# A change to a kernel

A Trainium2 kernel in Tile. Each change is traced through the code before it is run; then its result is given, and at the end why.

## The kernel

This version passes the check below. Parts that the changes do not touch are left out, as marked.

~~~python
import math
from contextlib import ExitStack
import numpy as np
import concourse.bass as bass
import concourse.tile as tile
from concourse import mybir
from concourse.bass import ts
from concourse._compat import with_exitstack
F32 = mybir.dt.float32
I32 = mybir.dt.int32
AF = mybir.ActivationFunctionType
ALU = mybir.AluOpType
AX = mybir.AxisListType
P = 128
B = 2
S = 1024
NT = B * S
NTC = NT // P
CPB = S // P
E = 256
KC = E // P
NBLK = NT // 512
BC = 512 // P
EPS = 1e-5
HD = 16
KV = 8
SLOT = 32
NQT = 4
HS = 24
INTER = 688
LUT = 16
F0 = [(i * P, min(P, INTER - i * P)) for i in range((INTER + P - 1) // P)]
NF0 = len(F0)
WLUT = 2 * KC * INTER + NF0 * E
NLEV = 7
NE = 8
EI = 176
EXP_CH = NE * EI
SH_CH = 2 * EI
MOE_CH = EXP_CH + SH_CH
F1 = [(i * P, min(P, MOE_CH - i * P)) for i in range((MOE_CH + P - 1) // P)]
NF1 = len(F1)
NFE = EXP_CH // P
C_ID, C_SEL, C_LEV, C_ST = 0, P, 2 * P, 2 * P + 8 * P
C_PRIO = C_ST + P
C_ALL = C_PRIO + NE
def attention(nc, tc, xs, xnT, s_sb, wlut, ident, epst, wqkv_d, rope_d, lut_d, idx_d, wo_d):
    with ExitStack() as st:
        att = st.enter_context(tc.tile_pool(name="att", bufs=1))
        att2 = st.enter_context(tc.tile_pool(name="att2", bufs=2))
        psum = bass.MemoryType.PSUM
        one = st.enter_context(tc.tile_pool(name="one", bufs=3, space=psum))
        two = st.enter_context(tc.tile_pool(name="two", bufs=2, space=psum))
        ctxp = st.enter_context(tc.tile_pool(name="ctxp", bufs=1, space=psum))
        st.enter_context(tc.manual_schedule())
        def bank(name):
            return one.tile([P, 512], F32, tag="one", name=name)
        wqkv = att.tile([P, KC, 512], F32, name="wqkv")
        nc.scalar.dma_start(wqkv, wqkv_d)
        rope = att.tile([P, 2, CPB, 8], F32, name="rope")
        nc.scalar.dma_start(rope, rope_d)
        lut = att.tile([P, LUT], F32, name="lut")
        nc.gpsimd.dma_start(lut, lut_d)
        wo = att.tile([P, KC, E], F32, name="wo")
        nc.gpsimd.dma_start(wo, wo_d)
        knat = []
        for k in range(4):
            kn = att.tile([P, KV, SLOT], F32, name=f"knat{k}")
# ... lines 69 to 72 left out
        for b in range(B):
            qns.append(att.tile([P, NQT, CPB, 4, SLOT], F32, name=f"qn{b}"))
            kTs.append(att.tile([P, 2, S], F32, name=f"kT{b}"))
        vpad = att.tile([P, NTC, KV, SLOT], F32, name="vpad")
# ... lines 77 to 83 left out
        def stats(b):
            mv = att.tile([P, CPB, 2], F32, name=f"mv_a{b}")
            for c in range(CPB):
                bst = att2.tile([P, 6], F32, tag="bst", name=f"bst_a{b}_{c}", bufs=4)
                nc.vector.bn_stats(bst, xs[:, b * CPB + c, :])
                nc.vector.bn_aggr(mv[:, c, :], bst)
            rstd = att.tile([P, CPB], F32, name=f"rstd_a{b}")
            nc.scalar.activation(rstd, mv[:, :, 1], AF.Sqrt, bias=epst)
            nc.vector.reciprocal(rstd, rstd)
            mvs.append(mv)
            rstds.append(rstd)
        xns, rots = {}, {}
        def norm(b, c):
            t = b * CPB + c
            xn = att2.tile([P, E], F32, tag="xn", name=f"xn0_{t}", bufs=4)
            nc.vector.tensor_scalar(
                xn, xs[:, t, :], mvs[b][:, c, 0:1], rstds[b][:, c : c + 1], ALU.subtract, ALU.mult
            )
            xns[t] = xn
        def turn_x(b, c):
            t = b * CPB + c
            ps = bank(f"xnTp_{t}")
            for kc in range(KC):
                for k in range(2):
                    nc.tensor.transpose(
                        ps[:, (2 * kc + k) * P : (2 * kc + k + 1) * P], xns[t + k][:, ts(kc, P)], ident
                    )
            nc.scalar.copy(
                xnT[:, :, t * P : (t + 2) * P], ps.rearrange("p (k s) -> p k s", k=KC)
            )
        def qkv(b, c):
# ... lines 115 to 121 left out
            cs = att2.tile([P, 2, HS, 8], F32, tag="cs", name=f"cs_{t}", bufs=1)
            sn = att2.tile([P, 2, HS, 8], F32, tag="sn", name=f"sn_{t}", bufs=1)
# ... lines 124 to 138 left out
                def heads(a):
                    return a if dst is kn else a.rearrange("p (t i) d -> p t i d", i=4)
# ... lines 141 to 146 left out
        def turn_k(b, c):
            pk = bank(f"kTp_{b}_{c}")
            pkv = pk.rearrange("p (j k s) -> p j k s", j=2, k=2)
            for j in range(2):
                for k in range(2):
                    nc.tensor.transpose(
                        pkv[:, j, k, :], knat[(c + k) % 4][:, ts(j, 4), :], ident
                    )
            nc.scalar.copy(
                kTs[b][:, :, c * P : (c + 2) * P], pk.rearrange("p (j s) -> p j s", j=2)
            )
        LSTEP = WLUT // 8
        codes = {}
        def decode(piece, j):
            at = slice(piece * LSTEP, (piece + 1) * LSTEP)
            if j == 0:
                codes[piece] = att2.tile([P, LSTEP], I32, tag="idx", name=f"idx_{piece}")
                nc.sync.dma_start(codes[piece], idx_d[:, at])
            dst = wlut[:, at]
            if j:
                dst = att2.tile([P, LSTEP], F32, tag="pick", name=f"pick_{piece}_{j}")
# ... lines 168 to 172 left out
        GROUPS = B * NQT
        UNITS = 16 * GROUPS
        qTs, tops, es, cxs, cts, ctxs = {}, {}, {}, {}, {}, {}
        def turn_q(g, h, tag):
            b, T = divmod(g, NQT)
            ps = bank(f"{tag}p_{g}_{h}")
            for c in range(BC):
                nc.tensor.transpose(ps[:, ts(c, P)], qns[b][:, T, BC * h + c], ident)
            qT = att2.tile([P, 512], F32, tag=tag, name=f"{tag}_{g}_{h}")
            nc.scalar.copy(qT, ps)
            qTs[tag, g, h] = qT
        def largest(n, pair):
# ... lines 185 to 187 left out
            if half == 0 and pair == 0:
                tops[g, c] = att2.tile([P, 2, 4], F32, tag="top", name=f"top_{g}_{c}", bufs=4)
            ps = two.tile([P, 2, 512], F32, tag="two", name=f"mx_{n}_{pair}")
# ... lines 191 to 209 left out
        def weigh(n, i):
            g, u = divmod(n, 16)
            b, T = divmod(g, NQT)
            h, c = divmod(u, 8)
            at = slice(SLOT * i, SLOT * (i + 1))
            ps = bank(f"sc_{n}_{i}")
            nc.tensor.matmul(
                ps, kTs[b][at, T // 2, ts(c, P)], qTs["qTb", g, h][at, :], start=True, stop=True
            )
            e = att2.tile([P, 512], F32, tag="e", name=f"e_{n}_{i}", bufs=13)
            nc.scalar.activation(e, ps, AF.Exp, scale=1.0 / math.sqrt(E))
            es[n, i] = e
        def gather(n):
# ... lines 223 to 227 left out
            if c == 0:
                cxs[g, h] = ctxp.tile([P, 512], F32, tag="cx", name=f"cx_{g}_{h}")
# ... lines 230 to 237 left out
            if c == CPB - 1:
                ct = att2.tile([P, 512], F32, tag="ct", name=f"ct_{g}_{h}", bufs=1)
                nc.scalar.copy(ct, cxs.pop((g, h)))
                cts[g, h] = ct
        def divide(g, h):
            b, T = divmod(g, NQT)
            if b not in ctxs:
                ctxs[b] = att.tile([P, CPB, E], F32, tag="ctx", name=f"ctx_{b}")
# ... lines 246 to 250 left out
            rd = att2.tile([P, BC, 4, 1], F32, tag="rd", name=f"rd_{g}_{h}")
# ... lines 252 to 258 left out
        def project(b, c):
# ... lines 260 to 263 left out
            cT = att2.tile([P, KC, P], F32, tag="cT", name=f"cT_{t}")
# ... lines 265 to 271 left out
        AHEAD = 12
# ... lines 273 to 302 left out
        for n in range(0, UNITS + 2, 2):
            on = n < UNITS
            a, m = n, n + AHEAD
            ahead = m < UNITS
            def top(k, pair):
                if ahead:
                    largest(m + k, pair)
            def wt(k, i):
                if on:
                    weigh(a + k, i)
# ... lines 313 to 370 left out
):
    nc = tc.nc
    pers = ctx.enter_context(tc.tile_pool(name="pers", bufs=1))
    def bank2(name):
        return big.tile([P, 2, 512], F32, tag="big", name=name)
    def bank1(name):
        return acc.tile([P, 512], F32, tag="acc", name=name)
    xs = pers.tile([P, NTC, E], F32, name="xs")
    x_v = x_d.rearrange("(c p) e -> p c e", p=P)
    for n in range(NBLK):
        nc.sync.dma_start(xs[:, ts(n, BC), :], x_v[:, ts(n, BC), :])
    cst = pers.tile([P, C_ALL], F32, name="cst")
    nc.gpsimd.dma_start(cst, cst_d)
    ident = cst[:, C_ID : C_ID + P]
    densel = cst[:, C_SEL : C_SEL + P]
    levels = cst[:, C_LEV : C_LEV + 8 * P]
    after = cst[:, C_ST : C_ST + P]
    prio = cst[:, C_PRIO : C_PRIO + NE]
    epst = pers.tile([P, 1], F32, name="epst")
    nc.vector.memset(epst, EPS)
    onet = pers.tile([P, 1], F32, name="onet")
    nc.vector.memset(onet, 1.0)
    xnT = pers.tile([P, KC, NT], F32, name="xnT")
    s_sb = pers.tile([P, NTC, E], F32, name="s_sb")
    small = ctx.enter_context(tc.tile_pool(name="small", bufs=2))
    def row_stats(mv, src, name):
        st = small.tile([P, 6], F32, tag="bst", name=f"bst_{name}", bufs=4)
        nc.vector.bn_stats(st, src)
        nc.vector.bn_aggr(mv, st)
    def inv_std(mv, n, name):
        sd = small.tile([P, NTC], F32, tag="sd", name=f"sd_{name}")
        nc.scalar.activation(sd[:, :n], mv[:, :n, 1], AF.Sqrt, bias=epst)
        rstd = small.tile([P, NTC], F32, tag="rstd", name=f"rstd_{name}")
        nc.vector.reciprocal(rstd[:, :n], sd[:, :n])
        return rstd
    def norm_stats(rows, name):
        mv = small.tile([P, NTC, 2], F32, tag="mv", name=f"mv_{name}")
        for k, src in enumerate(rows):
            row_stats(mv[:, k, :], src, f"{name}_{k}")
        return mv, inv_std(mv, len(rows), name)
    def normalize(out, src, mv, rstd, k):
        nc.vector.tensor_scalar(
            out, src, mv[:, k, 0:1], rstd[:, k : k + 1], ALU.subtract, ALU.mult
        )
    def transpose_block(srcs, name):
        ps = bank2(name)
        for kc in range(KC):
            for k, s in enumerate(srcs):
                nc.tensor.transpose(ps[:, kc, ts(k, P)], s[:, ts(kc, P)], ident)
        return ps
    with tc.tile_pool(name="ffw", bufs=1) as ffw:
        wlut = ffw.tile([P, WLUT], F32, name="wlut")
# ... lines 423 to 428 left out
        big = ctx.enter_context(tc.tile_pool(name="big", bufs=3, space=bass.MemoryType.PSUM))
        acc = ctx.enter_context(tc.tile_pool(name="acc", bufs=2, space=bass.MemoryType.PSUM))
        with tc.tile_pool(name="ff0", bufs=2) as ff0:
            for n in range(NBLK):
                hT = ff0.tile([P, NF0, 512], F32, tag="hT", name=f"h0_{n}")
                for f, (lo, sz) in enumerate(F0):
# ... lines 435 to 444 left out
                    sg = ff0.tile([P, 512], F32, tag="sg", name=f"sg0_{n}_{f}")
                    nc.scalar.activation(sg[:sz], ps[:sz, 0, :], AF.Silu)
                    nc.vector.tensor_tensor(hT[:sz, f, :], sg[:sz], ps[:sz, 1, :], ALU.mult)
                for k in range(BC):
# ... lines 449 to 458 left out
                    g = ff0.tile([P, E], F32, tag="g", name=f"g0_{t}")
                    nc.scalar.activation(g, po[:, 0:E], AF.Silu)
                    sgt = ff0.tile([P, E], F32, tag="sgt", name=f"sgt0_{t}")
                    nc.gpsimd.tensor_tensor(sgt, s_sb[:, t, :], g, ALU.mult)
                    nc.gpsimd.tensor_tensor(xs[:, t, :], xs[:, t, :], sgt, ALU.add)
    moe = ctx.enter_context(tc.tile_pool(name="moe", bufs=1))
    wg1 = moe.tile([P, KC, MOE_CH], F32, name="wg1")
    wu1 = moe.tile([P, KC, MOE_CH], F32, name="wu1")
    esel = moe.tile([NE, EXP_CH], F32, name="esel")
    comb = moe.tile([P, NTC, NE], F32, name="comb")
    with tc.tile_pool(name="rec", bufs=1) as rec, tc.tile_pool(name="rec2", bufs=2) as rec2:
        gate = rec.tile([P, KC, NE], F32, name="gate")
        nc.sync.dma_start(gate, gate_d)
        gb = rec.tile([P, 2, KC], F32, name="gb")
        nc.sync.dma_start(gb, gb_d)
        w1 = rec.tile([P, KC, 6, E], F32, name="w1")
        nc.sync.dma_start(w1, w1_d)
        bw = rec.tile([P, E], F32, name="bw")
        nc.sync.dma_start(bw, bw_d)
        msk = rec.tile([P, NLEV, P], I32, name="msk")
        nc.sync.dma_start(msk, msk_d)
        nc.sync.dma_start(wg1, wg_d)
        nc.sync.dma_start(wu1, wu_d)
        nc.sync.dma_start(esel, esel_d)
        def normed(t, name):
            xn = rec2.tile([P, E], F32, tag="xn", name=name, bufs=4)
            normalize(xn, xs[:, t, :], mva, ra, t)
            return xn
        mva, ra = norm_stats([xs[:, t, :] for t in range(NTC)], "b")
        mvb = small.tile([P, NTC, 2], F32, tag="mvb", name="mvb", bufs=1)
# ... lines 489 to 506 left out
        RS = [P, NTC, NE]
        def wide(ap):
            return ap.unsqueeze(2).to_broadcast(RS)
        def rt(name, shape=RS):
            return rec.tile(shape, F32, name=name)
        prow = prio.unsqueeze(1).to_broadcast(RS)
        lg, mx, sm, pr = rt("lg"), rt("mx", [P, NTC]), rt("sm", [P, NTC]), rt("pr")
# ... lines 514 to 523 left out
        for k in range(2):
# ... lines 525 to 530 left out
            if k == 0:
                nc.vector.scalar_tensor_tensor(left, hot, -2.0, pr, ALU.mult, ALU.add)
                src = left
            tops.append(m)
            hots.append(hot)
        den = rt("den", [P, NTC])
        nc.vector.tensor_tensor(den, tops[0], tops[1], ALU.add)
        nc.vector.tensor_scalar(den, den, 1e-20, None, ALU.add)
        nc.vector.reciprocal(den, den)
        nc.vector.tensor_tensor(hots[0], hots[0], hots[1], ALU.add)
        nc.vector.tensor_tensor(pr, pr, hots[0], ALU.mult)
        nc.vector.tensor_tensor(comb, pr, wide(den), ALU.mult)
        def block(n):
            rows, tcs = [], list(range(n * BC, (n + 1) * BC))
            for t in tcs:
                xn = normed(t, f"xn1b_{t}")
                x2 = rec2.tile([P, E], F32, tag="x2", name=f"x2_{t}", bufs=4)
                normalize(x2, xn, mvb, rb, t)
                rows.append(x2)
            ps = transpose_block(rows, f"x2Tp_{n}")
            x2T = rec.tile([P, KC, 512], F32, tag="x2T", name=f"x2T_{n}")
            for kc in range(KC):
                nc.vector.tensor_scalar(
                    x2T[:, kc, :],
                    ps[:, kc, :],
                    gb[:, 0, kc : kc + 1],
                    gb[:, 1, kc : kc + 1],
                    ALU.mult,
                    ALU.add,
                )
            def project_T(which, name):
                pp = bank2(name)
                for m in range(KC):
                    for kc in range(KC):
                        nc.tensor.matmul(
                            pp[:, m, :],
                            w1[:, kc, which, ts(m, P)],
                            x2T[:, kc, :],
                            start=(kc == 0),
                            stop=(kc == KC - 1),
                        )
                return pp
            wxT = rec.tile([P, KC, 512], F32, tag="tmp", name=f"wxT_{n}")
            nc.vector.tensor_copy(wxT, project_T(0, f"wxp_{n}"))
            rT = rec2.tile([P, KC, 512], F32, tag="rT", name=f"rT_{n}")
            nc.scalar.activation(rT, project_T(1, f"rp_{n}"), AF.Sigmoid)
            kT = rec2.tile([P, KC, 512], F32, tag="kT1", name=f"kT1_{n}")
            nc.vector.tensor_copy(kT, project_T(2, f"kp_{n}"))
            kv = rec2.tile([P, BC, 2 * E], F32, tag="kv", name=f"kv_{n}")
            z = rec2.tile([P, BC, E], F32, tag="z", name=f"z_{n}")
            for k, t in enumerate(tcs):
                pp = bank2(f"kvz_{t}")
                for kc in range(KC):
                    nc.tensor.matmul(
                        pp[:, 0, :],
                        x2T[:, kc, ts(k, P)],
                        w1[:, kc, 2:4, :],
                        start=(kc == 0),
                        stop=(kc == KC - 1),
                    )
                for kc in range(KC):
                    nc.tensor.matmul(
                        pp[:, 1, 0:E],
                        wxT[:, kc, ts(k, P)],
                        w1[:, kc, 4, :],
                        start=(kc == 0),
                        stop=(kc == KC - 1),
                    )
                nc.scalar.copy(kv[:, k, :], pp[:, 0, :])
                nc.vector.tensor_tensor(z[:, k, :], pp[:, 1, 0:E], bw, ALU.add)
            az = rec.tile([P, BC, E], F32, tag="tmp", name=f"az_{n}")
            nc.vector.scalar_tensor_tensor(az, z, -1.0, z, ALU.mult, ALU.max)
            nc.scalar.activation(az, az, AF.Exp, scale=-1.0)
            nc.scalar.activation(az, az, AF.Ln, bias=onet)
            nc.vector.scalar_tensor_tensor(z, z, 0.0, az, ALU.max, ALU.add)
            return rT, kT, kv, z
        st, blocks = [], {}
        for b in range(B):
            s = rec.tile([P, 2, P], F32, name=f"state{b}")
            nc.gpsimd.memset(s, 0.0)
            st.append(s)
        for c in range(CPB):
            for b in range(B):
                t = b * CPB + c
                if c % BC == 0:
                    blocks[b] = block(t // BC)
                rT, kT1, kv, spl = blocks[b]
                k4 = c % BC
                tok = ts(k4, P)
                rdec, kdec, tot = [], [], []
                for m in range(2):
                    ps = bank2(f"dec_{t}_{m}")
                    for h in range(2):
                        nc.tensor.matmul(
                            ps[:, h, :],
                            spl[:, k4, ts(m, P)],
                            levels[:, ts(h, 512)],
                            start=True,
                            stop=True,
                        )
                    d = rec2.tile([P, 8, P], F32, tag=f"dec{m}", name=f"d_{t}_{m}")
                    nc.scalar.activation(
                        d, ps.rearrange("p h (l s) -> p (h l) s", s=P), AF.Exp, scale=-1.0
                    )
                    k = rec2.tile([P, NLEV, P], F32, tag=f"kdec{m}", name=f"k_{t}_{m}")
                    nc.gpsimd.tensor_tensor(
                        k,
                        d[:, 0:NLEV, :],
                        kT1[:, m : m + 1, tok].to_broadcast([P, NLEV, P]),
                        ALU.mult,
                    )
                    end = rec2.tile([P, 1], F32, tag=f"end{m}", name=f"end_{t}_{m}")
                    nc.gpsimd.tensor_copy(end, d[:, NLEV, P - 1 : P])
                    nc.vector.tensor_tensor(
                        d, d, rT[:, m : m + 1, tok].to_broadcast([P, 8, P]), ALU.mult
                    )
                    rdec.append(d)
                    kdec.append(k)
                    tot.append(end)
                pe = bank1(f"kend_{t}")
                nc.tensor.matmul(pe[:, 0:E], after, spl[:, k4, :], start=True, stop=True)
                kend = rec2.tile([P, E], F32, tag="kend", name=f"ke_{t}")
                nc.scalar.activation(kend, pe[:, 0:E], AF.Exp, scale=-1.0)
                nc.gpsimd.tensor_tensor(kend, kend, kv[:, k4, 0:E], ALU.mult)
                w = rec2.tile([P, 2, 2, P], F32, tag="w", name=f"w_{t}")
                for lp in range(4):
                    ps = bank2(f"lev_{t}_{lp}")
                    psv = ps.rearrange("p a (l m s) -> p a l m s", l=2, m=2)
                    for l2 in range(2):
                        lev = 2 * lp + l2 - 1
                        for m in range(2):
                            for par in range(2):
                                at = slice(64 * par, 64 * (par + 1))
                                if lev < 0:
                                    lhsT, rhs = kT1[at, m, tok], rT[at, m, tok]
                                else:
                                    lhsT, rhs = kdec[m][at, lev, :], rdec[m][at, lev, :]
                                nc.tensor.matmul(
                                    psv[:, par, l2, m, :], lhsT, rhs, start=True, stop=True
                                )
                    for l2 in range(2):
                        lev = 2 * lp + l2 - 1
                        if lev < 0:
                            nc.vector.tensor_tensor(
                                w,
                                psv[:, :, l2],
                                ident.unsqueeze(1).unsqueeze(1).to_broadcast([P, 2, 2, P]),
                                ALU.mult,
                            )
                        else:
                            nc.vector.copy_predicated(
                                w,
                                msk[:, lev, :].unsqueeze(1).unsqueeze(1).to_broadcast([P, 2, 2, P]),
                                psv[:, :, l2],
                            )
                py = bank2(f"y_{t}")
                for m in range(2):
                    nc.tensor.matmul(
                        py[:, m, 0:P], st[b][:, m, :], rdec[m][:, NLEV, :], start=True, stop=False
                    )
                    for par in range(2):
                        at = slice(64 * par, 64 * (par + 1))
                        lo = E + P * m + 64 * par
                        nc.tensor.matmul(
                            py[at, m, 0:P],
                            kv[:, k4, lo : lo + 64],
                            w[:, par, m, :],
                            start=False,
                            stop=True,
                        )
                yT = rec2.tile([P, 2, P], F32, tag="yT", name=f"yT_{t}")
                nc.scalar.copy(yT, py[:, :, 0:P])
                pu = bank1(f"up_{t}")
                for m in range(2):
                    nc.tensor.matmul(
                        pu[:, ts(m, P)],
                        kend[:, ts(m, P)],
                        kv[:, k4, E + P * m : E + P * (m + 1)],
                        start=True,
                        stop=True,
                    )
                for m in range(2):
                    for par in range(2):
                        at = slice(64 * par, 64 * (par + 1))
                        nc.vector.scalar_tensor_tensor(
                            st[b][at, m, at],
                            st[b][at, m, at],
                            tot[m][at],
                            pu[at, P * m + 64 * par : P * m + 64 * (par + 1)],
                            ALU.mult,
                            ALU.add,
                        )
                po = bank1(f"s1_{t}")
                for m in range(2):
                    nc.tensor.matmul(
                        po[:, 0:E], yT[:, m, :], w1[:, m, 5, :], start=(m == 0), stop=(m == 1)
                    )
                nc.scalar.copy(s_sb[:, t, :], po[:, 0:E])
    with tc.tile_pool(name="ff1", bufs=2) as ff1:
        out_v = out_d.rearrange("(c p) e -> p c e", p=P)
        wd1 = ff1.tile([P, NF1, E], F32, name="wd1", bufs=1)
        nc.sync.dma_start(wd1, wd_d)
        for n in range(NBLK):
            combT = ff1.tile([NE, 512], F32, tag="combT", name=f"combT_{n}")
            pc = bank1(f"combTp_{n}")
            for k in range(BC):
                nc.tensor.matmul(
                    pc[:NE, ts(k, P)], comb[:, n * BC + k, :], ident, start=True, stop=True
                )
            nc.vector.tensor_copy(combT, pc[:NE, :])
            hT = ff1.tile([P, NF1, 512], F32, tag="hT1", name=f"h1_{n}")
            for f, (lo, sz) in enumerate(F1):
# ... lines 743 to 752 left out
                sg = ff1.tile([P, 512], F32, tag="sg1", name=f"sg1_{n}_{f}")
# ... lines 754 to 765 left out
            for k in range(BC):
# ... lines 767 to 776 left out
                g = ff1.tile([P, E], F32, tag="g1", name=f"g1_{t}")
                nc.scalar.activation(g, po[:, 0:E], AF.Silu)
                nc.gpsimd.tensor_tensor(g, s_sb[:, t, :], g, ALU.mult)
                o = ff1.tile([P, E], F32, tag="o", name=f"o_{t}")
                nc.gpsimd.tensor_tensor(o, xs[:, t, :], g, ALU.add)
                nc.sync.dma_start(out_v[:, t, :], o)
def _chunks(w, n):
    return np.ascontiguousarray(w.reshape((n, P) + w.shape[1:]).swapaxes(0, 1))
def _qkv_rows():
    q = np.empty((2, 2 * KV, 8), np.int64)
    k = np.empty((2, KV, 8), np.int64)
    for half in range(2):
        for dd in range(8):
# ... lines 790 to 794 left out
            for h in range(KV):
                k[half, h, dd] = d * KV + h
    v = np.array([[d * KV + h for d in range(HD)] for h in range(KV)])
    return q, k, v
def _constants():
    f = np.float32
    pos = np.arange(S, dtype=f)
    freq = f(1.0) / np.power(f(10000.0), np.arange(0, 8, dtype=f) * f(2.0) / f(HD))
    ang = (pos[:, None] * freq[None, :]).astype(f)
    rope = np.stack([_chunks(np.cos(ang).astype(f), CPB), _chunks(np.sin(ang).astype(f), CPB)], 1)
    cst = np.zeros((P, C_ALL), f)
    cst[:, C_ID : C_ID + P] = np.eye(P, dtype=f)
    for m in range(P):
        cst[SLOT * (m // SLOT) + HD, C_SEL + m] = 1.0
    u = np.arange(P)[:, None]
    t = np.arange(P)[None, :]
    msk = np.zeros((P, NLEV, P), np.int32)
    for lev in range(NLEV):
        m = 1 << lev
        second = (t // m) % 2 == 1
        lo = np.where(second, (t // m) * m, t + 1)
        hi = np.where(second, t, (t // m + 1) * m - 1)
        cst[:, C_LEV + lev * P : C_LEV + (lev + 1) * P] = (u >= lo) & (u <= hi)
        msk[:, lev, :] = (u // (2 * m) == t // (2 * m)) & ((u // m) % 2 == 0) & second
    cst[:, C_LEV + NLEV * P : C_LEV + 8 * P] = u <= t
    cst[:, C_ST : C_ST + P] = u > t
    cst[:, C_PRIO:] = np.arange(NE, 0, -1)
    esel = np.zeros((NE, EXP_CH), f)
    esel[np.arange(EXP_CH) // EI, np.arange(EXP_CH)] = 1.0
    return rope, cst, esel, msk
def _arrays(i):
    rq, rk, rv = _qkv_rows()
    wq, wk, wv = i["L0_attn_W_Q"], i["L0_attn_W_K"], i["L0_attn_W_V"]
    qk = np.concatenate([wq[rq], wk[rk]], axis=1).reshape(384, E)
    wqkv = np.concatenate([qk, wv[rv].reshape(P, E)], axis=0).T
    rows = [
        ((4 * (T // 2) + s) * 2 + T % 2) * HD + d for T in range(NQT) for s in range(4) for d in range(HD)
    ]
    wo = _chunks(i["L0_attn_W_O"][:, rows].T, KC)
    down = np.zeros((NF0 * P, E), i["L0_ffn_down_idx"].dtype)
    down[:INTER] = i["L0_ffn_down_idx"].T
    idx = np.concatenate(
        [
            _chunks(i["L0_ffn_gate_idx"].T, KC).reshape(P, -1),
            _chunks(i["L0_ffn_up_idx"].T, KC).reshape(P, -1),
            _chunks(down, NF0).reshape(P, -1),
        ],
        axis=1,
    )
    w1 = np.stack([i[f"L1_attn_{n}"] for n in ("Wx", "Wr", "Wk", "Wv", "Ww", "Wout")], axis=1)
    gb = np.stack([i["L1_attn_gamma"].reshape(KC, P).T, i["L1_attn_beta"].reshape(KC, P).T], 1)
    def rows(experts, shared):
        return np.concatenate([i[experts].reshape(EXP_CH, E), i[shared]], axis=0).T
    wd = np.zeros((NF1 * P, E), np.float32)
    wd[:EXP_CH] = i["L1_ffn_expert_down"].transpose(0, 2, 1).reshape(EXP_CH, E)
    wd[EXP_CH:MOE_CH] = i["L1_ffn_shared_down"].T
    rope, cst, esel, msk = _constants()
    arrays = {
        "x": i["L0_attn_x"].reshape(NT, E),
        "wqkv": _chunks(wqkv, KC),
        "wo": wo,
        "rope": rope,
        "lut": np.broadcast_to(i["L0_ffn_lut"][None, :], (P, LUT)),
        "idx": idx,
        "w1": _chunks(w1, KC),
        "gb": gb,
        "bw": np.broadcast_to(i["L1_attn_bw"][None, :], (P, E)),
# ... lines 862 to 864 left out
        "wd": _chunks(wd, NF1),
        "cst": cst,
        "esel": esel,
        "msk": msk,
    }
    return {f"in_{n}": np.ascontiguousarray(a) for n, a in arrays.items()}
def kernel(**inputs):
    import concourse.bacc as bacc
# ... lines 873 to 875 left out
    args = [
        nc.dram_tensor(n, a.shape, mybir.dt.from_np(a.dtype), kind="ExternalInput").ap()
        for n, a in arrays.items()
    ]
    out = nc.dram_tensor("out_x", (NT, E), F32, kind="ExternalOutput").ap()
# ... lines 881 to 885 left out
~~~

## The check

Each version is built for the chip and then run in the instruction-level simulator with its race detector on. The run must end, and the outputs must be finite and agree with the reference within bounds. A version can fail by a data race, a semaphore race, a deadlock, NaN or inf, wrong values, a read of memory that it has not written, or a refusal by the build. The simulator fills memory that was never written with NaN and refuses most reads of bytes that still belong to an earlier tile. Tile gives a tile its slot at its first write; tiles of one tag take their slots in the order in which the code first writes them, while other ready work may be reordered; a deadlock over slots is found when the kernel is built.

## Change 1, to the kernel above

~~~diff
--- before.py
+++ after.py
@@ -33,6 +33,8 @@
 NF0 = len(F0)
 WLUT = 2 * KC * INTER + NF0 * E
 NLEV = 7
+HALF = P // 2
+NH = 64
 NE = 8
 EI = 176
 EXP_CH = NE * EI
@@ -41,8 +43,8 @@
 F1 = [(i * P, min(P, MOE_CH - i * P)) for i in range((MOE_CH + P - 1) // P)]
 NF1 = len(F1)
 NFE = EXP_CH // P
-C_ID, C_SEL, C_LEV, C_ST = 0, P, 2 * P, 2 * P + 8 * P
-C_PRIO = C_ST + P
+C_ID = 0
+C_PRIO = P
 C_ALL = C_PRIO + NE
 def attention(nc, tc, xs, xnT, s_sb, wlut, ident, epst, wqkv_d, rope_d, lut_d, idx_d, wo_d):
     with ExitStack() as st:
@@ -382,14 +384,9 @@
     cst = pers.tile([P, C_ALL], F32, name="cst")
     nc.gpsimd.dma_start(cst, cst_d)
     ident = cst[:, C_ID : C_ID + P]
-    densel = cst[:, C_SEL : C_SEL + P]
-    levels = cst[:, C_LEV : C_LEV + 8 * P]
-    after = cst[:, C_ST : C_ST + P]
     prio = cst[:, C_PRIO : C_PRIO + NE]
     epst = pers.tile([P, 1], F32, name="epst")
     nc.vector.memset(epst, EPS)
-    onet = pers.tile([P, 1], F32, name="onet")
-    nc.vector.memset(onet, 1.0)
     xnT = pers.tile([P, KC, NT], F32, name="xnT")
     s_sb = pers.tile([P, NTC, E], F32, name="s_sb")
     small = ctx.enter_context(tc.tile_pool(name="small", bufs=2))
@@ -473,9 +470,9 @@
         nc.sync.dma_start(gb, gb_d)
         w1 = rec.tile([P, KC, 6, E], F32, name="w1")
         nc.sync.dma_start(w1, w1_d)
-        bw = rec.tile([P, E], F32, name="bw")
+        bw = rec.tile([P, KC], F32, name="bw")
         nc.sync.dma_start(bw, bw_d)
-        msk = rec.tile([P, NLEV, P], I32, name="msk")
+        msk = rec.tile([P, NLEV, HALF], I32, name="msk")
         nc.sync.dma_start(msk, msk_d)
         nc.sync.dma_start(wg1, wg_d)
         nc.sync.dma_start(wu1, wu_d)
@@ -540,7 +537,30 @@
         nc.vector.tensor_tensor(hots[0], hots[0], hots[1], ALU.add)
         nc.vector.tensor_tensor(pr, pr, hots[0], ALU.mult)
         nc.vector.tensor_tensor(comb, pr, wide(den), ALU.mult)
-        def block(n):
+        nbw = rec.tile([P, KC], F32, name="nbw")
+        nc.vector.tensor_scalar(nbw, bw, -1.0, None, ALU.mult)
+        wxw = rec.tile([P, KC, E], F32, name="wxw")
+        ps = bank1("wxwp")
+        psv = ps.rearrange("p (k d) -> p k d", k=KC)
+        for kc in range(KC):
+            for k in range(KC):
+                nc.tensor.matmul(
+                    psv[:, kc, :],
+                    w1[:, k, 0, ts(kc, P)],
+                    w1[:, k, 4, :],
+                    start=(k == 0),
+                    stop=(k == KC - 1),
+                )
+        nc.scalar.copy(wxw, psv)
+        zero = rec.tile([P, KC, NH], F32, name="zero")
+        nc.vector.memset(zero, 0.0)
+        rds = []
+        for b in range(B):
+            rd = rec.tile([P, 2, KC, 512], F32, name=f"rd{b}")
+            nc.gpsimd.memset(rd, 0.0)
+            rds.append(rd)
+        carry = [zero, zero]
+        def inputs(b, n):
             rows, tcs = [], list(range(n * BC, (n + 1) * BC))
             for t in tcs:
                 xn = normed(t, f"xn1b_{t}")
@@ -548,7 +568,7 @@
                 normalize(x2, xn, mvb, rb, t)
                 rows.append(x2)
             ps = transpose_block(rows, f"x2Tp_{n}")
-            x2T = rec.tile([P, KC, 512], F32, tag="x2T", name=f"x2T_{n}")
+            x2T = rec2.tile([P, KC, 512], F32, tag="x2T", name=f"x2T_{n}")
             for kc in range(KC):
                 nc.vector.tensor_scalar(
                     x2T[:, kc, :],
@@ -558,174 +578,198 @@
                     ALU.mult,
                     ALU.add,
                 )
-            def project_T(which, name):
+            def project_T(w, name):
                 pp = bank2(name)
                 for m in range(KC):
                     for kc in range(KC):
                         nc.tensor.matmul(
                             pp[:, m, :],
-                            w1[:, kc, which, ts(m, P)],
+                            w[:, kc, ts(m, P)],
                             x2T[:, kc, :],
                             start=(kc == 0),
                             stop=(kc == KC - 1),
                         )
                 return pp
-            wxT = rec.tile([P, KC, 512], F32, tag="tmp", name=f"wxT_{n}")
-            nc.vector.tensor_copy(wxT, project_T(0, f"wxp_{n}"))
+            ad = rec2.tile([P, KC, 512], F32, tag="ad", name=f"ad_{n}")
+            pp = project_T(wxw, f"zp_{n}")
+            for m in range(KC):
+                nc.scalar.activation(
+                    ad[:, m, :], pp[:, m, :], AF.Sigmoid, bias=nbw[:, m : m + 1], scale=-1.0
+                )
             rT = rec2.tile([P, KC, 512], F32, tag="rT", name=f"rT_{n}")
-            nc.scalar.activation(rT, project_T(1, f"rp_{n}"), AF.Sigmoid)
-            kT = rec2.tile([P, KC, 512], F32, tag="kT1", name=f"kT1_{n}")
-            nc.vector.tensor_copy(kT, project_T(2, f"kp_{n}"))
-            kv = rec2.tile([P, BC, 2 * E], F32, tag="kv", name=f"kv_{n}")
-            z = rec2.tile([P, BC, E], F32, tag="z", name=f"z_{n}")
-            for k, t in enumerate(tcs):
-                pp = bank2(f"kvz_{t}")
-                for kc in range(KC):
-                    nc.tensor.matmul(
-                        pp[:, 0, :],
-                        x2T[:, kc, ts(k, P)],
-                        w1[:, kc, 2:4, :],
-                        start=(kc == 0),
-                        stop=(kc == KC - 1),
-                    )
-                for kc in range(KC):
-                    nc.tensor.matmul(
-                        pp[:, 1, 0:E],
-                        wxT[:, kc, ts(k, P)],
-                        w1[:, kc, 4, :],
-                        start=(kc == 0),
-                        stop=(kc == KC - 1),
-                    )
-                nc.scalar.copy(kv[:, k, :], pp[:, 0, :])
-                nc.vector.tensor_tensor(z[:, k, :], pp[:, 1, 0:E], bw, ALU.add)
-            az = rec.tile([P, BC, E], F32, tag="tmp", name=f"az_{n}")
-            nc.vector.scalar_tensor_tensor(az, z, -1.0, z, ALU.mult, ALU.max)
-            nc.scalar.activation(az, az, AF.Exp, scale=-1.0)
-            nc.scalar.activation(az, az, AF.Ln, bias=onet)
-            nc.vector.scalar_tensor_tensor(z, z, 0.0, az, ALU.max, ALU.add)
-            return rT, kT, kv, z
-        st, blocks = [], {}
-        for b in range(B):
-            s = rec.tile([P, 2, P], F32, name=f"state{b}")
-            nc.gpsimd.memset(s, 0.0)
-            st.append(s)
-        for c in range(CPB):
-            for b in range(B):
-                t = b * CPB + c
-                if c % BC == 0:
-                    blocks[b] = block(t // BC)
-                rT, kT1, kv, spl = blocks[b]
-                k4 = c % BC
-                tok = ts(k4, P)
-                rdec, kdec, tot = [], [], []
-                for m in range(2):
-                    ps = bank2(f"dec_{t}_{m}")
-                    for h in range(2):
+            nc.scalar.activation(rT, project_T(w1[:, :, 1, :], f"rp_{n}"), AF.Sigmoid)
+            kd = rec2.tile([P, KC, 512], F32, tag="kd", name=f"kd_{n}")
+            nc.scalar.copy(kd, project_T(w1[:, :, 2, :], f"kp_{n}"))
+            v = rec2.tile([P, BC, E], F32, tag="v", name=f"v_{n}")
+            for k in range(0, BC, 2):
+                pp = bank1(f"vp_{n}_{k}")
+                ppv = pp.rearrange("p (k d) -> p k d", k=2)
+                for k2 in range(2):
+                    for kc in range(KC):
                         nc.tensor.matmul(
-                            ps[:, h, :],
-                            spl[:, k4, ts(m, P)],
-                            levels[:, ts(h, 512)],
+                            ppv[:, k2, :],
+                            x2T[:, kc, ts(k + k2, P)],
+                            w1[:, kc, 3, :],
+                            start=(kc == 0),
+                            stop=(kc == KC - 1),
+                        )
+                nc.scalar.copy(v[:, k : k + 2, :], ppv)
+            for par in range(2):
+                at = slice(64 * par, 64 * (par + 1))
+                nc.vector.tensor_tensor(rds[b][at, par], rT[at], ad[at], ALU.mult)
+            w = rec2.tile([P, BC, KC, 2, P], F32, tag="w", name=f"w_{n}")
+            for m in range(KC):
+                ps = bank2(f"dia_{n}_{m}")
+                psv = ps.rearrange("p a (c s) -> p a c s", c=BC)
+                for c in range(BC):
+                    for par in range(2):
+                        at = slice(64 * par, 64 * (par + 1))
+                        nc.tensor.matmul(
+                            psv[:, par, c, :],
+                            kd[at, m, ts(c, P)],
+                            rT[at, m, ts(c, P)],
                             start=True,
                             stop=True,
                         )
-                    d = rec2.tile([P, 8, P], F32, tag=f"dec{m}", name=f"d_{t}_{m}")
-                    nc.scalar.activation(
-                        d, ps.rearrange("p h (l s) -> p (h l) s", s=P), AF.Exp, scale=-1.0
+                nc.vector.tensor_tensor(
+                    w[:, :, m].rearrange("p c a s -> p a c s"),
+                    psv,
+                    ident.unsqueeze(1).unsqueeze(1).to_broadcast([P, 2, BC, P]),
+                    ALU.mult,
+                )
+            return ad, kd, v, w
+        def level(b, n, lev):
+            ad, kd, v, w = blocks[n]
+            rd, m = rds[b], 1 << lev
+            ps = bank2(f"lev_{n}_{lev}")
+            psv = ps.rearrange("p h (c a s) -> p (h c) a s", c=BC, a=2)
+            for c in range(BC):
+                for pr in range(KC):
+                    nc.tensor.matmul(
+                        psv[:, c * KC + pr],
+                        kd[:, pr, ts(c, P)],
+                        rd[:, :, pr, ts(c, P)].rearrange(
+                            "p a (n h s) -> p a n h s", h=2, s=m
+                        )[:, :, :, 1, :],
+                        start=True,
+                        stop=True,
                     )
-                    k = rec2.tile([P, NLEV, P], F32, tag=f"kdec{m}", name=f"k_{t}_{m}")
-                    nc.gpsimd.tensor_tensor(
-                        k,
-                        d[:, 0:NLEV, :],
-                        kT1[:, m : m + 1, tok].to_broadcast([P, NLEV, P]),
-                        ALU.mult,
+            nb = HALF // m
+            nc.vector.copy_predicated(
+                w.rearrange("p c r a (n h s) -> p (c r a) n h s", h=2, s=m)[:, :, :, 1, :],
+                msk[:, lev, :]
+                .rearrange("p (n s) -> p n s", s=m)
+                .unsqueeze(1)
+                .to_broadcast([P, 16, nb, m]),
+                ps.rearrange("p h (q n s) -> p (h q) n s", n=nb, s=m),
+            )
+            if lev == 0:
+                dec = ad.rearrange("p r (n h) -> p (r n) h", h=2)
+            else:
+                dec = sums[n].rearrange("p r (n h) -> p (r n) h", h=2)
+            rv = rd.rearrange("p a r (n h s) -> p a (r n) h s", h=2, s=m)
+            kv = kd.rearrange("p r (n h s) -> p (r n) h s", h=2, s=m)
+            q = 512 // m
+            for par in range(2):
+                nc.vector.tensor_tensor(
+                    rv[:, par, :, 1, :],
+                    rv[:, par, :, 1, :],
+                    dec[:, :, 0:1].to_broadcast([P, q, m]),
+                    ALU.mult,
+                )
+            nc.vector.tensor_tensor(
+                kv[:, :, 0, :], kv[:, :, 0, :], dec[:, :, 1:2].to_broadcast([P, q, m]), ALU.mult
+            )
+            up = rec2.tile([P, KC, 256 // m], F32, tag=f"up{lev}", name=f"up_{n}_{lev}")
+            nc.vector.tensor_tensor(
+                up.rearrange("p r n -> p (r n)"), dec[:, :, 0], dec[:, :, 1], ALU.mult
+            )
+            sums[n] = up
+        def outputs(b, n):
+            ad, kd, v, w = blocks[n]
+            rd = rds[b]
+            pt = bank2(f"kTp_{n}")
+            for c in range(BC):
+                for m in range(KC):
+                    nc.tensor.transpose(
+                        pt[:, c // 2, (c % 2 * KC + m) * P : (c % 2 * KC + m + 1) * P],
+                        kd[:, m, ts(c, P)],
+                        ident,
                     )
-                    end = rec2.tile([P, 1], F32, tag=f"end{m}", name=f"end_{t}_{m}")
-                    nc.gpsimd.tensor_copy(end, d[:, NLEV, P - 1 : P])
-                    nc.vector.tensor_tensor(
-                        d, d, rT[:, m : m + 1, tok].to_broadcast([P, 8, P]), ALU.mult
-                    )
-                    rdec.append(d)
-                    kdec.append(k)
-                    tot.append(end)
-                pe = bank1(f"kend_{t}")
-                nc.tensor.matmul(pe[:, 0:E], after, spl[:, k4, :], start=True, stop=True)
-                kend = rec2.tile([P, E], F32, tag="kend", name=f"ke_{t}")
-                nc.scalar.activation(kend, pe[:, 0:E], AF.Exp, scale=-1.0)
-                nc.gpsimd.tensor_tensor(kend, kend, kv[:, k4, 0:E], ALU.mult)
-                w = rec2.tile([P, 2, 2, P], F32, tag="w", name=f"w_{t}")
-                for lp in range(4):
-                    ps = bank2(f"lev_{t}_{lp}")
-                    psv = ps.rearrange("p a (l m s) -> p a l m s", l=2, m=2)
-                    for l2 in range(2):
-                        lev = 2 * lp + l2 - 1
-                        for m in range(2):
-                            for par in range(2):
-                                at = slice(64 * par, 64 * (par + 1))
-                                if lev < 0:
-                                    lhsT, rhs = kT1[at, m, tok], rT[at, m, tok]
-                                else:
-                                    lhsT, rhs = kdec[m][at, lev, :], rdec[m][at, lev, :]
-                                nc.tensor.matmul(
-                                    psv[:, par, l2, m, :], lhsT, rhs, start=True, stop=True
-                                )
-                    for l2 in range(2):
-                        lev = 2 * lp + l2 - 1
-                        if lev < 0:
-                            nc.vector.tensor_tensor(
-                                w,
-                                psv[:, :, l2],
-                                ident.unsqueeze(1).unsqueeze(1).to_broadcast([P, 2, 2, P]),
-                                ALU.mult,
-                            )
-                        else:
-                            nc.vector.copy_predicated(
-                                w,
-                                msk[:, lev, :].unsqueeze(1).unsqueeze(1).to_broadcast([P, 2, 2, P]),
-                                psv[:, :, l2],
-                            )
-                py = bank2(f"y_{t}")
-                for m in range(2):
-                    nc.tensor.matmul(
-                        py[:, m, 0:P], st[b][:, m, :], rdec[m][:, NLEV, :], start=True, stop=False
-                    )
+            ke = rec2.tile([P, BC, E], F32, tag="ke", name=f"ke_{n}", bufs=1)
+            nc.scalar.copy(ke.rearrange("p (h c) d -> p h (c d)", h=2), pt)
+            pu = bank1(f"add_{n}")
+            puv = pu.rearrange("p (c m j) -> p c m j", c=BC, m=KC)
+            for c in range(BC):
+                for m in range(KC):
                     for par in range(2):
                         at = slice(64 * par, 64 * (par + 1))
-                        lo = E + P * m + 64 * par
+                        ch = slice(P * m + 64 * par, P * m + 64 * (par + 1))
                         nc.tensor.matmul(
-                            py[at, m, 0:P],
-                            kv[:, k4, lo : lo + 64],
-                            w[:, par, m, :],
+                            puv[at, c, m, :], ke[:, c, ch], v[:, c, ch], start=True, stop=True
+                        )
+            st = rec2.tile([P, BC, KC, NH], F32, tag=f"st{b}", name=f"st_{n}")
+            states = [carry[b]] + [st[:, c] for c in range(BC)]
+            for c in range(BC):
+                for m in range(KC):
+                    nc.vector.scalar_tensor_tensor(
+                        st[:, c, m, :],
+                        states[c][:, m, :],
+                        sums[n][:, m, c : c + 1],
+                        puv[:, c, m, :],
+                        ALU.mult,
+                        ALU.add,
+                    )
+            carry[b] = st[:, BC - 1]
+            py = bank2(f"y_{n}")
+            pyv = py.rearrange("p m (c s) -> p m c s", c=BC)
+            for c in range(BC):
+                for m in range(KC):
+                    for par in range(2):
+                        at = slice(64 * par, 64 * (par + 1))
+                        ch = slice(P * m + 64 * par, P * m + 64 * (par + 1))
+                        nc.tensor.matmul(
+                            pyv[at, m, c, :],
+                            v[:, c, ch],
+                            w[:, c, m, par, :],
+                            start=True,
+                            stop=False,
+                        )
+                for m in range(KC):
+                    for par in range(2):
+                        at = slice(64 * par, 64 * (par + 1))
+                        nc.tensor.matmul(
+                            pyv[at, m, c, :],
+                            states[c][at, m, :],
+                            rd[at, par, m, ts(c, P)],
                             start=False,
                             stop=True,
                         )
-                yT = rec2.tile([P, 2, P], F32, tag="yT", name=f"yT_{t}")
-                nc.scalar.copy(yT, py[:, :, 0:P])
-                pu = bank1(f"up_{t}")
-                for m in range(2):
-                    nc.tensor.matmul(
-                        pu[:, ts(m, P)],
-                        kend[:, ts(m, P)],
-                        kv[:, k4, E + P * m : E + P * (m + 1)],
-                        start=True,
-                        stop=True,
-                    )
-                for m in range(2):
-                    for par in range(2):
-                        at = slice(64 * par, 64 * (par + 1))
-                        nc.vector.scalar_tensor_tensor(
-                            st[b][at, m, at],
-                            st[b][at, m, at],
-                            tot[m][at],
-                            pu[at, P * m + 64 * par : P * m + 64 * (par + 1)],
-                            ALU.mult,
-                            ALU.add,
+            yT = rec2.tile([P, KC, 512], F32, tag="yT", name=f"yT_{n}", bufs=1)
+            nc.scalar.copy(yT, py)
+            for k in range(0, BC, 2):
+                po = bank1(f"s1_{n}_{k}")
+                pov = po.rearrange("p (k d) -> p k d", k=2)
+                for k2 in range(2):
+                    for m in range(KC):
+                        nc.tensor.matmul(
+                            pov[:, k2, :],
+                            yT[:, m, ts(k + k2, P)],
+                            w1[:, m, 5, :],
+                            start=(m == 0),
+                            stop=(m == KC - 1),
                         )
-                po = bank1(f"s1_{t}")
-                for m in range(2):
-                    nc.tensor.matmul(
-                        po[:, 0:E], yT[:, m, :], w1[:, m, 5, :], start=(m == 0), stop=(m == 1)
-                    )
-                nc.scalar.copy(s_sb[:, t, :], po[:, 0:E])
+                nc.scalar.copy(s_sb[:, n * BC + k : n * BC + k + 2, :], pov)
+        blocks, sums = {}, {}
+        for i in range(CPB // BC):
+            pair = [(b, b * CPB // BC + i) for b in range(B)]
+            for b, n in pair:
+                blocks[n] = inputs(b, n)
+            for lev in range(NLEV):
+                for b, n in pair:
+                    level(b, n, lev)
+            for b, n in pair:
+                outputs(b, n)
     with tc.tile_pool(name="ff1", bufs=2) as ff1:
         out_v = out_d.rearrange("(c p) e -> p c e", p=P)
         wd1 = ff1.tile([P, NF1, E], F32, name="wd1", bufs=1)
@@ -804,21 +848,12 @@
     rope = np.stack([_chunks(np.cos(ang).astype(f), CPB), _chunks(np.sin(ang).astype(f), CPB)], 1)
     cst = np.zeros((P, C_ALL), f)
     cst[:, C_ID : C_ID + P] = np.eye(P, dtype=f)
-    for m in range(P):
-        cst[SLOT * (m // SLOT) + HD, C_SEL + m] = 1.0
+    cst[:, C_PRIO:] = np.arange(NE, 0, -1)
+    msk = np.zeros((P, NLEV, HALF), np.int32)
     u = np.arange(P)[:, None]
-    t = np.arange(P)[None, :]
-    msk = np.zeros((P, NLEV, P), np.int32)
     for lev in range(NLEV):
-        m = 1 << lev
-        second = (t // m) % 2 == 1
-        lo = np.where(second, (t // m) * m, t + 1)
-        hi = np.where(second, t, (t // m + 1) * m - 1)
-        cst[:, C_LEV + lev * P : C_LEV + (lev + 1) * P] = (u >= lo) & (u <= hi)
-        msk[:, lev, :] = (u // (2 * m) == t // (2 * m)) & ((u // m) % 2 == 0) & second
-    cst[:, C_LEV + NLEV * P : C_LEV + 8 * P] = u <= t
-    cst[:, C_ST : C_ST + P] = u > t
-    cst[:, C_PRIO:] = np.arange(NE, 0, -1)
+        t = np.array([t for t in range(P) if t >> lev & 1])[None, :]
+        msk[:, lev, :] = (u >> lev + 1 == t >> lev + 1) & (u >> lev & 1 == 0)
     esel = np.zeros((NE, EXP_CH), f)
     esel[np.arange(EXP_CH) // EI, np.arange(EXP_CH)] = 1.0
     return rope, cst, esel, msk
@@ -841,7 +876,9 @@
         ],
         axis=1,
     )
-    w1 = np.stack([i[f"L1_attn_{n}"] for n in ("Wx", "Wr", "Wk", "Wv", "Ww", "Wout")], axis=1)
+    w1 = np.stack(
+        [i["L1_attn_Wx"].T] + [i[f"L1_attn_{n}"] for n in ("Wr", "Wk", "Wv", "Ww", "Wout")], axis=1
+    )
     gb = np.stack([i["L1_attn_gamma"].reshape(KC, P).T, i["L1_attn_beta"].reshape(KC, P).T], 1)
     def rows(experts, shared):
         return np.concatenate([i[experts].reshape(EXP_CH, E), i[shared]], axis=0).T
@@ -858,7 +895,7 @@
         "idx": idx,
         "w1": _chunks(w1, KC),
         "gb": gb,
-        "bw": np.broadcast_to(i["L1_attn_bw"][None, :], (P, E)),
+        "bw": i["L1_attn_bw"].reshape(KC, P).T,
         "gate": _chunks(i["L1_ffn_gate_w"].T, KC),
         "wg": _chunks(rows("L1_ffn_expert_gate", "L1_ffn_shared_gate"), KC),
         "wu": _chunks(rows("L1_ffn_expert_up", "L1_ffn_shared_up"), KC),
~~~

### Trace

**Step 1. Inventory, in diff order.**
- Constants: `HALF`=64, `NH`=64. `C_SEL`, `C_LEV`, `C_ST` go; `C_ALL` is 136.
- Body: `densel`, `levels`, `after`, `onet` go.
- `bw` becomes [P,2], `msk` [P,7,64].
- New in `rec`: `nbw`, `wxw`, `zero`, `rd0`, `rd1`, plus one `acc` bank.
- `inputs`: tags x2T, ad, rT, kd, v, w (two slots each); `big` and `acc` banks.
- `level`: a `big` tile, in-place scaling of rd and kd, tags up0..up6.
- `outputs`: ke and yT (one slot), st0/st1 (two slots), banks kTp, add, y, s1.
- Driver: `i`=0,1 over pairs (0,0),(1,2) and (0,1),(1,3).
- Host: new `msk`, `Wx.T` in slot 0 of w1, `bw` as [P,KC].

**Step 2. Removed names.** Does anything still read them? `levels` and `after` served only the dec and kend matmuls, and `onet` only the Ln; all three go. `densel` is not a parameter of `attention(nc, tc, xs, xnT, s_sb, wlut, ident, epst, ...)`, so that function cannot reach it. The unshown body lines are not guessed at.

**Step 3. Combined weight.** `w1[:, k, 0, ts(kc, P)]` holds Wx.T[j,e], so the output is sum_j Wx[e,j]·Ww[j,d], rows e in chunk kc. `project_T` contracts over exactly that e. `psv` is 2x256 floats, one bank; the two groups run one after the other, and the second start clears bits, not the first group's data. z has its channel on partitions, matching `bw` as [P,KC]. sigmoid(-z-bw) equals exp(-softplus(z+bw)), the old decay. The values agree.

**Step 4. Level recurrence.** The old decay for u<t covers u+1..t.
- lev 0, m=1: rd=r·a_t and kd=k, which gives a_t for pair (t-1,t). Then odd rd is multiplied by `dec[:, :, 0:1]`=a_{t-1}, and even kd by a_{u+1}. q=512; `dec` has 2x256=512 rows.
- lev 3, m=8: sums from lev 2 are [P,2,64], giving `dec` 64 rows; q=512/8=64.
- lev 6, m=64: `dec` 8 rows, q=8; `up` is [P,2,4], one product per 128-token chunk.

Afterwards rd decays from the chunk start through t and kd to the chunk end, as the state terms need. The matmuls of a level are written before the in-place updates, so Tile orders write after read.

**Step 5. Mask and views.** `u >> lev + 1 == t >> lev + 1` parses as shifts by lev+1 and then a comparison; `u >> lev & 1 == 0` parses as ((u>>lev)&1)==0. Each level has 64 ascending t with bit lev set, matching (n s) of h=1. PSUM index (c·2+pr)·2+a runs 0..15, each with 64 floats: 1024 floats, two banks. `w` as (c r a) has the same order. Shapes are [P,16,nb,m]: 64x1 at lev 0, 8x8 at lev 3, 1x64 at lev 6. Each matmul emits 2·64=128 columns within one bank. The mask is int32 in SBUF and only one input is PSUM.

**Step 6. Are the other head's rows zero and written?** `nc.gpsimd.memset(rd, 0.0)` covers the whole tile; `rds[b][at, par]` fills one half for each par, and scaling zero by a finite sigmoid product stays zero. So K=128 still separates heads. `w` is written for both m over all c, a, s by the identity product before `copy_predicated`. Every `st` slice c is written before matmuls read it as state c+1; c=0 reads `zero` or the carry.

**Step 7. Slots.** Tags with two slots hold both blocks of a pair; the next pair is written after `outputs`. The carry `st[:, BC - 1]` of `i`=0 stays in slot 0 while `i`=1 takes slot 1. ke and yT are consumed before the next block's first write. `big` is 3x2 banks and `acc` 2, eight in all; no chain needs a fourth `big` or third `acc` tile. No cycle appears.

**Step 8. Row tiles in PSUM.** The diagonal matmuls use partitions 0-63 and 64-127 with full outputs; do they share a bank? `psv[:, par, c, :]` puts par in its own bank. In `pyv[at, m, c, :]`, the K=64 matmuls of par 0 and 1 do share bank m. Their outputs are partitions 0-63 and 64-127, disjoint quadrants. The Trainium skill's PSUM page gives the collision between row tiles per bank x quadrant, so these stay apart; its quoted guide is stricter about the bank, which leaves some risk.

**Step 9. Accumulation bits.** For c=0: start on (m0,p0), (m0,p1), (m1,p0), (m1,p1), then four matmuls with `start=False`. Does the (m0,p1) start erase (m0,p0)'s bits? By the PSUM page the zero region is the bank times the quadrants written; M=64 clears only its own two. The next c starts after the earlier group is complete, for c=1 through c=3. Every accumulation adds.

**Step 10. State values.** `puv[at, c, m, :]` is ke.T·v, [64,64], from end-decayed kd. The transposes place (c%2·2+m)·128 in bank c//2, which `ke` unpacks in order. State rows i contract with r_i and yield channel j on `at`. This matches. The scalar operand `sums[n][:, m, c : c + 1]` is the chunk decay.

**Step 11. SBUF bytes per partition.**
- pers: 3·16384+544+32=49728.
- small: 768.
- moe: 14080·2+5632+512=34304.
- rec: 64+32+12288+32+1792+32+2048+512+16384=33184; printed router tiles: 1216.
- rec2: xn and x2 8192; x2T, ad, rT, kd, v 40960; w 16384; up 8128; ke 4096; st 8192; yT 4096: 90048.

The sum is 209248 against about 212,800 (about 208 KiB), leaving about 3,600. Unshown `rt` tiles (`left`, `hot`, `m`, perhaps helpers) must fit there. `left`, two `hot` and two `m` take 1664. The rest cannot be formed.

**Step 12. Weighing.** No printed line yields a certain fault. The tightest points are the SBUF margin and the shared bank of the state matmuls. The riskiest new access is `pyv[at, m, c, :]` with `start=False`; `at` limits each write and clear to its own quadrants. The forecast is a pass.

Verdict before the run: it passes the check (chance of passing: 77 in 100).

### Result

The version passed the check. It also gave the right result on a Trainium2 chip.

## Why change 1 passed

A near version deadlocked:

~~~text
DeadlockException: Deadlock detected!
Tile st_1_6796 (needed by I-6797, InstTensorScalarPtr from kernel.py::715) is waiting for a slot of tag 'st' of pool 'rec2' (bufs=2); all of that tag's slots are held by st_0_6246, st_2_6330.
Tile gu1_0_1_6962 (needed by I-6963, InstMatmult from kernel.py::790) is waiting for a slot of tag 'big' of pool 'big' (bufs=3); all of that tag's slots are held by gu1_0_0_6951, y_1_6805, y_3_6889.
If the tiles on a line above must be live at the same time, raise bufs= for their tag or give some of them another tag.
  line 918, in kernel: with tile.TileContext(nc) as tc:
~~~

From that version to this one:

~~~diff
--- before.py
+++ after.py
@@ -709,5 +709,5 @@
                             puv[at, c, m, :], ke[:, c, ch], v[:, c, ch], start=True, stop=True
                         )
-            st = rec2.tile([P, BC, KC, NH], F32, tag="st", name=f"st_{n}")
+            st = rec2.tile([P, BC, KC, NH], F32, tag=f"st{b}", name=f"st_{n}")
             states = [carry[b]] + [st[:, c] for c in range(BC)]
             for c in range(BC):
~~~

The place most easily broken is the state carried between blocks. `carry[b] = st[:, BC - 1]` keeps the last slice alive until that batch's next block reads it as `states[0]`, in the `scalar_tensor_tensor` that first writes the next `st` tile. Old and new tile must therefore exist together.

The tiles are first written in the order st_0, st_2, st_1, st_3. With the single tag `"st"` and two slots, st_0 and st_2 hold both. st_1 gets a slot only at its first write, and that instruction itself reads st_0. st_2 is still needed by st_3, which comes later. The message names this: st_1 waits, slots "held by st_0_6246, st_2_6330".

`tag=f"st{b}"` gives each batch two slots: st_0 with st_1, and st_2 with st_3. No third tile of either tag exists. The message's `big` line is likely a consequence: y_1 and y_3 need later states for their final matmuls and keep their slots, so gu1_0_1 cannot start.

The rule, that a slot comes at the first write and is freed only after the tile's last access, read or write, comes from the stated behaviour of Tile and fits the message. Before the change, each `state{b}` was one `rec` tile updated in place, so nothing had to be handed over.

The trace in hindsight. Step 7 decided it: "stays in slot 0 while `i`=1 takes slot 1" is the arrangement the near version lacked, though step 12 ranked other places as riskier. The byte sum recounts to 209248, leaving about 3,600. Step 11's remaining router tiles rested on left-out lines and assumed shapes; the build settles that they fit. Step 2 also left unshown body lines open. Step 8's doubt, two row tiles in one bank but in disjoint quadrants, is settled for this kernel by the correct chip run, not by the simulator pass.

To carry over. When an in-place state becomes rotating tiles carried across interleaved streams, list the first writes of its tag in order and check that the slots cover every stream's old tile plus the new one whose first write reads it.
